# A change to a kernel

A Trainium2 kernel in raw Bass. Each change is traced through the code before it is run; then its result is given, and at the end why.

## The inputs

The reference program's inputs, by name, type and shape:

~~~text
x: float32 [8, 112, 256]
ctx_1024: float32 [8, 375, 256]
mask_BxS2_ff1: float32 [8, 375]
L0_xattn_Wq: float32 [256, 256]
L0_xattn_bq: float32 [256]
L0_xattn_Wk: float32 [256, 256]
L0_xattn_bk: float32 [256]
L0_xattn_Wv: float32 [256, 256]
L0_xattn_bv: float32 [256]
L0_xattn_Wo: float32 [256, 256]
L0_xattn_bo: float32 [256]
L0_ffn_Wg: float32 [256, 8]
L0_ffn_W1: float32 [8, 256, 1024]
L0_ffn_b1: float32 [8, 1024]
L0_ffn_W2: float32 [8, 1024, 256]
L0_ffn_b2: float32 [8, 256]
L1_xattn_Wq: float32 [256, 256]
L1_xattn_bq: float32 [256]
L1_xattn_Wk: float32 [256, 256]
L1_xattn_bk: float32 [256]
L1_xattn_Wv: float32 [256, 256]
L1_xattn_bv: float32 [256]
L1_ffn_W1: float32 [1024, 256]
L1_ffn_b1: float32 [1024]
L1_ffn_W2: float32 [256, 1024]
L1_ffn_b2: float32 [256]
L1_ffn_scale: float32 []
~~~

## The kernel

This version passes the check below. Parts that the changes do not touch are left out, as marked.

~~~python
from contextlib import ExitStack
import numpy as np
import concourse.bass as bass
from concourse import mybir
ALU = mybir.AluOpType
ACT = mybir.ActivationFunctionType
F32 = mybir.dt.float32
BF16 = mybir.dt.bfloat16
I32 = mybir.dt.int32
AX = mybir.AxisListType
P = 128
NB, S, D = 8, 112, 256
S2, KC = 375, 125
NKC = S2 // KC
DT = D // P
H, DK = 16, 16
E, F = 8, 1024
FT = F // P
CAP = NB * S // E
T = NB * S
EPS = 1e-5
HG = 4
UNITS = NKC * (H // HG)
VW = DK + 1
ROWS = 6 * DK
Q_PIECES = (0, 1, 2, 0, 1, 0)
K_PIECES = (0, 1, 0, 1, 0, 2)
RING = 4
PIPE = {
# ... lines 30 to 42 left out
FIRST_K = 3
POOL_K = 2
QW, QCHUNKS, FIRST_Q = 2 * S, NB // 2, 2
Q_UNITS = {7: "QX", 10: "QP", 11: "QS"}
MAX_FROM = 6
POOL_J = 1
GATHER_AHEAD = 3
AT_STEPS = NB + 5
FFN_AT = 8
CTX_FILL = {"C2": 1, "C3": 1, "C4": 4, "C5": 1, "C6": 2}
CTX_BEFORE_EXPERTS = 10
def steps():
    for i in range(-2, NB + 2):
        for u in range(UNITS):
            yield i, u
def max_heads(i, u):
    at = UNITS * i + u - MAX_FROM + 2 * UNITS
    for m in range(at * H // UNITS, (at + 1) * H // UNITS):
        if 0 <= m < NB * H:
            yield divmod(m, H)
def extras(i, u):
    for stage, behind in PIPE[u]:
        first = {"K": FIRST_K, "S": POOL_K, "V": 1}.get(stage[0], 0)
        if first <= i - behind < NB:
            yield stage, i - behind
    if u in Q_UNITS and FIRST_Q <= i + 3 < QCHUNKS:
        yield Q_UNITS[u], i + 3
def combined_in(i):
    return {0: (1, 2), 4: (6, 7)}.get(i, (i + 2,) if i < 4 else ())
# ... lines 72 to 80 left out
MOMENTS, ROWS_DONE = norm_orders()
def build(nc, A):
    out = A["out"]
    with ExitStack() as ctx:
        def sb(name, shape, dt=F32):
            return ctx.enter_context(nc.sbuf_tensor(name, shape, dt))
        def sem(name):
            return ctx.enter_context(nc.semaphore(name))
        k_dram = nc.dram_tensor("k_pieces_dram", (NB, 3, DT * P, S2), BF16).ap()
        q_dram = nc.dram_tensor("q_pieces_dram", (3, DT * P, T), BF16).ap()
        xg_dram = nc.dram_tensor("expert_in_dram", (2 * T, D), F32).ap()
        even_dram = nc.dram_tensor("even_rows_dram", (NB, 2, 4, D), F32).ap()
        eo_dram = nc.dram_tensor("expert_out_dram", (T, D), F32).ap()
        ctxT = sb("ctxT", [P, DT, NB * S2])
        xres = sb("xres", [S, NB, D])
        xn = sb("xn", [S, NB, D])
        xT = sb("xT", [P, DT, T])
        w_in = sb("w_in", [P, 4, DT, D])
# ... lines 99 to 103 left out
        fb1col = sb("fb1col", [P, FT])
# ... lines 105 to 116 left out
        def cut(region, n):
            a = at[0]
            at[0] += n
            assert at[0] <= region.shape[1], (at[0], region.shape)
            return region[:, a:a + n]
# ... lines 122 to 124 left out
        w1f = cut(stackf, DT * F).rearrange("p (k f) -> p k f", k=DT)
        w2f = cut(stackf, FT * D).rearrange("p (f o) -> p f o", f=FT)
# ... lines 127 to 155 left out
        stage = ring[:, 2:4, :].rearrange("p a n -> p (a n)")
# ... lines 157 to 167 left out
        late = ring[:, :, :].rearrange("p a n -> p (a n)")
# ... lines 169 to 174 left out
        maskr = cut(late, NB * S2).rearrange("p (b k) -> p b k", b=NB)
        assert at[0] <= ring.shape[2]
        sc = [cut(late, S2) for _ in range(2)]
        pr = [cut(late, S2) for _ in range(2)]
        pT1 = [cut(late, NKC * S).rearrange("p (c s) -> p c s", c=NKC) for _ in range(2)]
        sm1 = cut(late, 4 * NB).rearrange("p (b j) -> p b j", j=4)
        gT = [cut(late, FT * S).rearrange("p (f s) -> p f s", f=FT) for _ in range(2)]
        at_late = at[0]
        at[0] = 0
        ctx_flat = ctxT[:, :, :].rearrange("p k t -> p (k t)")
        w1b1 = cut(ctx_flat, DT * F).rearrange("p (k f) -> p k f", k=DT)
        w2b1 = cut(ctx_flat, FT * D).rearrange("p (f o) -> p f o", f=FT)
        at[0] = at_late
        def w2_part(w, m, j):
            return w.rearrange("p (r m) (j o) -> p m j r o", m=DT, j=4)[:, m, j]
        w1b = [cut(late, DT * F).rearrange("p (k f) -> p k f", k=DT), w1b1]
        w2b = [w2b0, w2b1]
        even1 = [cut(late, 4 * D).rearrange("p (j d) -> p j d", j=4) for _ in range(2)]
        even2 = [cut(late, 4 * D).rearrange("p (j d) -> p j d", j=4) for _ in range(2)]
        odd = [cut(late, DT * 8).rearrange("p (k j) -> p k j", k=DT) for _ in range(2)]
        outs = [cut(late, D) for _ in range(2)]
        scale_t = sb("scale_t", [P, 1])
        ps = ctx.enter_context(nc.psum_tensor("ps", [P, 8, 512], F32))
        def bank(n):
            return ps[:, n, :]
        filled = [sem(f"bank{n}_filled") for n in range(8)]
        drained = [sem(f"bank{n}_drained") for n in range(8)]
        fills, drains = [0] * 8, [0] * 8
        place = {}
        def filled_at(key):
            n, c, _ = place[key]
            return filled[n], c
        def drained_at(key):
            n, _, c = place[key]
            return drained[n], c
        ld = {n: sem(f"loaded_{n}") for n in
              ("wq", "wk", "wv", "wo", "bias", "wg", "b1", "rows",
               "at1w", "at1rows", "ffnw", "mask", "ffnb1", "scale")}
# ... lines 213 to 247 left out
        mask_ready = sem("mask_terms_ready")
        at_ready = sem("second_scores_ready")
        exp_ready = sem("second_probs_ready")
        xbv_ready = sem("x_plus_bv_ready")
        xb2_ready = sem("x_plus_b2_ready")
        even_written = [sem(f"even_rows_written{n}") for n in range(2)]
        ld_even1 = [sem(f"even_rows_for_w1_loaded{n}") for n in range(2)]
        ld_even2 = [sem(f"even_rows_for_w2_loaded{n}") for n in range(2)]
        w1_ready = sem("w1_of_batch_ready")
        w2_ready = sem("w2_of_batch_ready")
        w2_pool_ready = sem("w2_of_batch_ready_by_gpsimd")
        gelu_ready = sem("gelu_ready")
        stored = [sem(f"out_stored{n}") for n in range(2)]
        dve = sem("dve_step")
        acts = sem("act_step")
# ... lines 263 to 265 left out
        def _(pe):
            def open_bank(key, n, fill=1):
                if drains[n]:
                    pe.wait_ge(drained[n], drains[n])
                fills[n] += fill
                drains[n] += 1
                place[key] = (n, fills[n], drains[n])
                return bank(n)
            def read(key):
                pe.wait_ge(*drained_at(key))
            ring_bank = [0]
            def next_bank(banks):
                ring_bank[0] += 1
                return banks[ring_bank[0] % len(banks)]
            def transpose_x(key, b, n):
                o = open_bank((key, b), n)[:, 0:DT * S].rearrange("p (k s) -> p k s", k=DT)
                for k in range(DT):
                    mm = pe.transpose(o[:, k, :], xn[:, b, k * P:(k + 1) * P], ident[0:S, 0:S])
                mm.then_inc(filled[n], 1)
            def project_k(b, ms, banks):
                pe.wait_ge(ld_ctx[b], 16)
# ... lines 287 to 293 left out
            def turn_x(c, banks):
                pe.wait_ge(xn_ready, 2 * (c + 1))
                for b in (2 * c, 2 * c + 1):
                    transpose_x("XT1", b, next_bank(banks))
# ... lines 298 to 307 left out
            def values(b, c):
                n = next_bank((6, 7))
                o = open_bank(("V", b, c), n)
                for k in range(DT):
                    mm = pe.matmul(o[0:KC, 0:D], ctxT[:, k, b * S2 + c * KC:b * S2 + (c + 1) * KC],
                                   w_in[:, 2, k, :], start=k == 0, stop=k == DT - 1)
                mm.then_inc(filled[n], 1)
# ... lines 315 to 328 left out
            def row_max(b, h):
                n = 2 + h % 2
                o = open_bank(("MX", b, h), n)
                pe.matmul(o[0:S, 0:S2], qstack[0:ROWS, h, b * S:(b + 1) * S], kstack[b % 3][0:ROWS, h, :],
                          start=True, stop=True).then_inc(filled[n], 1)
# ... lines 334 to 451 left out
            def expert_rows(e):
                n = 6 + e % 2
                pe.wait_ge(xe_loaded[e // 4], 16)
                transpose_x("XE", e, n)
# ... lines 456 to 505 left out
            def attend(stage, b):
                s = b % 2
                if stage == 0:
                    pe.wait_ge(xn_ready, ROWS_DONE[3, b])
                    transpose_x("XT3", b, 0)
                elif stage == 1:
                    if b == 0:
                        read("WQK")
                        read("WQKB")
                    read(("XT3", b))
                    o = open_bank(("QK", b), 1)
                    for m in range(DT):
                        for k in range(DT):
                            pe.matmul(o[:, m * S:(m + 1) * S], wqk[:, k, m * P:(m + 1) * P],
                                      xT[:, k, b * S:(b + 1) * S], start=k == 0, stop=k == DT - 1)
                    for k in range(DT):
                        mm = pe.matmul(o[0:S, 2 * S:2 * S + 1], xT[:, k, b * S:(b + 1) * S],
                                       qk_bias[:, DT + k:DT + k + 1], start=k == 0, stop=k == DT - 1)
                    mm.then_inc(filled[1], 1)
                elif stage == 2:
                    read(("QK", b))
                    o = open_bank(("S1", b), 2 + s)
                    for k in range(DT):
                        mm = pe.matmul(o[0:S, 0:S2], qkT[s][:, k, :], ctxT[:, k, b * S2:(b + 1) * S2],
                                       start=k == 0, stop=k == DT - 1)
                    mm.then_inc(filled[2 + s], 1)
                elif stage == 3:
                    pe.wait_ge(exp_ready, b + 1)
                    o = open_bank(("PT", b), 4)
                    for c in range(NKC):
                        mm = pe.transpose(o[0:KC, c * S:(c + 1) * S], pr[s][0:S, c * KC:(c + 1) * KC],
                                          ident[0:S, 0:S])
                    mm.then_inc(filled[4], 1)
                elif stage == 4:
                    read(("PT", b))
                    for c in range(NKC):
                        read(("CV", NKC * b + c))
                    o = open_bank(("O1", b), 6)
                    for c in range(NKC):
                        mm = pe.matmul(o[0:S, 0:D], pT1[s][0:KC, c, :], ctxV[0:KC, NKC * b + c, :],
                                       start=c == 0, stop=c == NKC - 1)
                    mm.then_inc(filled[6], 1)
                elif stage == 5:
                    pe.wait_ge(xn_ready, ROWS_DONE[4, b])
                    transpose_x("XT4", b, 7)
            def ffn(stage, b):
                s = b % 2
                if stage == 1:
                    read(("XT4", b))
                    pe.wait_ge(w1_ready, b + 1)
                    for half in range(2):
                        n = 2 * s + half
                        o = open_bank(("F1", b, half), n)
                        for f in range(4):
                            ft = 4 * half + f
                            for k in range(DT):
                                mm = pe.matmul(o[:, f * S:(f + 1) * S], w1b[s][:, k, ft * P:(ft + 1) * P],
                                               xT[:, k, b * S:(b + 1) * S], start=k == 0, stop=k == DT - 1)
                        mm.then_inc(filled[n], 1)
                elif stage == 2:
                    pe.wait_ge(gelu_ready, FT * (b + 1))
                    pe.wait_ge(w2_ready, b + 1)
                    pe.wait_ge(w2_pool_ready, b + 1)
                    n = 4 + s
                    o = open_bank(("F2", b), n)
                    for ft in range(FT):
                        mm = pe.matmul(o[0:S, 0:D], gT[s][:, ft, :], w2b[s][:, ft, :],
                                       start=ft == 0, stop=ft == FT - 1)
                    mm.then_inc(filled[n], 1)
            for i in range(FFN_AT + NB + 2):
                for stage in (4, 2, 3, 1, 0):
                    if 0 <= i - stage < NB:
                        attend(stage, i - stage)
                for stage in (1, 2):
                    if 0 <= i - FFN_AT - stage < NB:
                        ffn(stage, i - FFN_AT - stage)
                if 0 <= i - 5 < NB:
                    attend(5, i - 5)
        @block.scalar
        def _(act):
            n_act = [0]
            def step(ins):
                n_act[0] += 1
                ins.then_inc(acts, 1)
                act.wait_ge(acts, n_act[0])
            def full(key):
                act.wait_ge(*filled_at(key))
                return bank(place[key][0]), drained[place[key][0]]
            act.dma_start(w_in[:, 1, :, :], A["L0_xattn_Wk"].rearrange("(k p) n -> p k n", p=P)).then_inc(ld["wk"], 16)
            act.dma_start(w_in[:, 0, :, :], A["L0_xattn_Wq"].rearrange("(k p) n -> p k n", p=P)).then_inc(ld["wq"], 16)
            act.dma_start(bcol[:, :, :], A["bias_columns"]).then_inc(ld["bias"], 16)
            act.dma_start(w_in[:, 2, :, :], A["L0_xattn_Wv"].rearrange("(k p) n -> p k n", p=P)).then_inc(ld["wv"], 16)
            act.dma_start(w_in[:, 3, :, :], A["L0_xattn_Wo"].rearrange("(k p) n -> p k n", p=P)).then_inc(ld["wo"], 16)
            act.dma_start(wg[:, :, :], A["L0_ffn_Wg"].rearrange("(k p) n -> p k n", p=P)).then_inc(ld["wg"], 16)
            act.dma_start(browL0[:, :], A["L0_xattn_bo"].partition_broadcast(S)).then_inc(ld["rows"], 16)
            act.dma_start(b1col[:, :, :], A["L0_ffn_b1"]).then_inc(ld["b1"], 16)
            act.dma_start(fb1col[:, :], A["L1_ffn_b1"]).then_inc(ld["ffnb1"], 16)
            def copy_xT(key, b):
                o, free = full((key, b))
                act.activation(xT[:, :, b * S:(b + 1) * S], o[:, 0:DT * S].rearrange("p (k s) -> p k s", k=DT),
                               ACT.Copy).then_inc(free, 1)
            def split_k(b, ms):
                if b >= 2:
# ... lines 609 to 617 left out
                for m in range(DT):
                    act.wait_ge(*drained_at(("K", b, m)))
                act.activation(kp[b % 2][:, 0, :, :], kt[b % 2][:, :, :], ACT.Copy).then_inc(k_high, 1)
            def split_q(c):
# ... lines 622 to 632 left out
            def copy_chunk(c):
                for b in (2 * c, 2 * c + 1):
                    copy_xT("XT1", b)
            def copy_v(b, c):
                if c == 0 and b >= 2:
                    act.wait_ge(pv_units, UNITS * (b - 1))
                o, free = full(("V", b, c))
                act.activation(vones[b % 2][0:KC, c, :, 0:DK],
                               o[0:KC, 0:D].rearrange("p (h w) -> p h w", h=H), ACT.Copy).then_inc(free, 1)
# ... lines 642 to 650 left out
            def exps(b, u):
                w = UNITS * b + u
                o, free = full(("ST", b, u))
                if w >= 3:
                    act.wait_ge(pv_units, w - 2)
                act.activation(pT[w % 3][0:KC, :], o[0:KC, 0:HG * S], ACT.Exp, scale=DK ** -0.5).then_inc(free, 1)
# ... lines 657 to 692 left out
            def copy_context_values(n):
                for _ in range(n):
                    t = chunks_done[0]
                    chunks_done[0] += 1
                    o, free = full(("CV", t))
                    act.activation(ctxV[0:KC, t, :], o[0:KC, 0:D], ACT.Copy).then_inc(free, 1)
# ... lines 699 to 722 left out
            def attend(stage, b):
                s = b % 2
                if stage == 0:
                    copy_xT("XT3", b)
                elif stage == 1:
                    if b == 0:
                        act.wait_ge(*drained_at("WQKB"))
                    if b >= 2:
                        act.wait_ge(*drained_at(("S1", b - 2)))
                    o, free = full(("QK", b))
                    act.activation(tq[s][0:S, :], o[0:S, 2 * S:2 * S + 1], ACT.Identity, bias=bqbk[0:S, :])
                    for m in range(DT):
                        ins = act.activation(qkT[s][:, m, :], o[:, m * S:(m + 1) * S], ACT.Identity,
                                             bias=qk_bias[:, m:m + 1])
                    ins.then_inc(free, 1)
                elif stage == 2:
                    act.wait_ge(at_ready, b + 1)
                    if b >= 2:
                        act.wait_ge(*filled_at(("PT", b - 2)))
                    act.activation(pr[s][0:S, :], sc[s][0:S, :], ACT.Exp, bias=sm1[0:S, b, 1:2],
                                   scale=DK ** -0.5, accum_out=sm1[0:S, b, 2:3]).then_inc(exp_ready, 1)
                elif stage == 3:
                    o, free = full(("PT", b))
                    if b >= 2:
                        act.wait_ge(*filled_at(("O1", b - 2)))
                    act.activation(pT1[s][0:KC, :, :], o[0:KC, 0:NKC * S].rearrange("p (c s) -> p c s", c=NKC),
                                   ACT.Copy).then_inc(free, 1)
                elif stage == 5:
                    copy_xT("XT4", b)
            def gelu(b):
                if b == 0:
                    act.wait_ge(ld["ffnb1"], 16)
                if b >= 2:
                    act.wait_ge(*filled_at(("F2", b - 2)))
                for half in range(2):
                    o, free = full(("F1", b, half))
                    for f in range(4):
                        ft = 4 * half + f
                        act.activation(gT[b % 2][:, ft, :], o[:, f * S:(f + 1) * S], ACT.Gelu,
                                       bias=fb1col[:, ft:ft + 1]).then_inc(gelu_ready, 1)
                    act.wait_ge(gelu_ready, FT * b + 4 * half + 4)
                    act.sem_inc(free, 1)
            o, free = full("WQK")
            act.activation(wqk[:, :, :], o[:, 0:DT * D].rearrange("p (k e) -> p k e", k=DT), ACT.Copy)\
               .then_inc(free, 1)
            o, free = full("WQKB")
            act.activation(qk_bias[:, :], o[:, 0:2 * DT], ACT.Copy)
            act.activation(bqbk[0:S, :], o[0:S, 2 * DT:2 * DT + 1], ACT.Copy).then_inc(free, 1)
            copy_context_values(NB * NKC - chunks_done[0])
            for i in range(FFN_AT + NB + 1):
                for stage in (3, 1, 2, 0):
                    if 0 <= i - stage < NB:
                        attend(stage, i - stage)
                if 0 <= i - FFN_AT - 1 < NB:
                    gelu(i - FFN_AT - 1)
                if 0 <= i - 5 < NB:
                    attend(5, i - 5)
        @block.vector
        def _(v):
            n_dve = [0]
            def step(ins):
                n_dve[0] += 1
                ins.then_inc(dve, 1)
                v.wait_ge(dve, n_dve[0])
            def full(key):
                v.wait_ge(*filled_at(key))
                return bank(place[key][0]), drained[place[key][0]]
            def drained_by_me(key):
                v.wait_ge(*drained_at(key))
            def moments(b):
                step(v.bn_stats(stats[:, b, :], xres[:, b, :]))
                step(v.bn_aggr(mv[:, b, :], stats[:, b, :]))
                v.tensor_scalar(veps[:, b:b + 1], mv[:, b, 1:2], EPS, None, ALU.add).then_inc(var_ready, 1)
            def normalise(norm, b):
                v.wait_ge(rstd_ready, MOMENTS[norm, b])
                v.tensor_scalar(xn[:, b, :], xres[:, b, :], mv[:, b, 0:1], rstd[:, b:b + 1],
                                ALU.subtract, ALU.mult).then_inc(xn_ready, 1)
            def split_k(b):
                v.wait_ge(k_high, b + 1)
                step(v.tensor_tensor(kr[:, :, :], kt[b % 2][:, :, :], kp[b % 2][:, 0, :, :], ALU.subtract))
                step(v.tensor_copy(kp[b % 2][:, 1, :, :], kr[:, :, :]))
                v.tensor_tensor(kp[b % 2][:, 2, :, :], kr[:, :, :], kp[b % 2][:, 1, :, :], ALU.subtract)\
                 .then_inc(k_split, 1)
                v.wait_ge(k_split, b + 1)
# ... lines 807 to 835 left out
            def row_max(b, h):
                o, free = full(("MX", b, h))
                v.tensor_reduce(mneg[:, b % 2, h:h + 1], o[0:S, 0:S2], AX.X, ALU.max, negate=True).then_inc(free, 1)
# ... lines 839 to 913 left out
            def finish(e):
                o, free = full(("DN", e))
                v.wait_ge(ld_b2[e % 2], 16 * (e // 2 + 1))
                if e >= 2:
                    v.wait_ge(eo_stored[e % 2], 16 * (e // 2))
                v.tensor_tensor(eo[e % 2][:, :], o[0:S, 0:D], b2row[e % 2][:, :], ALU.add).then_inc(free, 1)
            for e in range(E):
# ... lines 921 to 923 left out
                for f in range(4):
                    ins = v.tensor_scalar(hid[e % 2][:, 4 + f, :], o[:, f * S:(f + 1) * S],
                                          b1col[:, e, 4 + f:5 + f], 0.0, ALU.add, ALU.max)
                ins.then_inc(free, 1)
                if e:
                    finish(e - 1)
            finish(E - 1)
            def combine(b):
                v.wait_ge(got_rows[b], 16)
                step(v.scalar_tensor_tensor(xres[:, b, :], xn[:, b, :], gate[:, b:b + 1], xres[:, b, :],
                                            ALU.mult, ALU.add))
                moments(b)
            def attend(stage, b):
                s = b % 2
                if stage == 2:
                    o, free = full(("S1", b))
                    v.wait_ge(mask_ready, b + 1)
                    if b >= 2:
                        v.wait_ge(exp_ready, b - 1)
                    v.scalar_tensor_tensor(sc[s][0:S, :], o[0:S, 0:S2], tq[s][0:S, :], maskr[0:S, b, :],
                                           ALU.add, ALU.add).then_inc(free, 1)
                    drained_by_me(("S1", b))
                    step(v.tensor_reduce(sm1[0:S, b, 0:1], sc[s][0:S, :], AX.X, ALU.max, negate=True))
                    v.tensor_scalar(sm1[0:S, b, 1:2], sm1[0:S, b, 0:1], DK ** -0.5, None, ALU.mult)\
                     .then_inc(at_ready, 1)
                elif stage == 4:
                    v.wait_ge(exp_ready, b + 1)
                    step(v.reciprocal(sm1[0:S, b, 3:4], sm1[0:S, b, 2:3]))
                    o, free = full(("O1", b))
                    v.wait_ge(xbv_ready, b + 1)
                    v.scalar_tensor_tensor(xres[:, b, :], o[0:S, 0:D], sm1[0:S, b, 3:4], xres[:, b, :],
                                           ALU.mult, ALU.add).then_inc(free, 1)
                    drained_by_me(("O1", b))
                    moments(b)
            def add_rank_one(which, b):
                s = b % 2
                if which == 1:
                    if b == 0:
                        v.wait_ge(ld["scale"], 16)
                        v.wait_ge(ld["ffnw"], 32)
                    if b >= 2:
                        v.wait_ge(w2_ready, b - 1)
                        v.wait_ge(w2_pool_ready, b - 1)
                        for half in range(2):
                            v.wait_ge(*filled_at(("F1", b - 2, half)))
                    drained_by_me(("XT4", b))
                    step(v.tensor_scalar(odd[s][:, :, :], xT[:, :, b * S + 2:b * S + 18:2], scale_t[:, :], None,
                                         ALU.mult))
                    v.wait_ge(ld_even1[s], 16 * (b // 2 + 1))
                    for k in range(DT):
                        for j in range(4):
                            ins = v.scalar_tensor_tensor(w1b[s][:, k, j * D:(j + 1) * D], even1[s][:, j, :],
                                                         odd[s][:, k, j:j + 1], w1f[:, k, j * D:(j + 1) * D],
                                                         ALU.mult, ALU.add)
                    ins.then_inc(w1_ready, 1)
                else:
                    if b >= 2:
                        v.wait_ge(*filled_at(("F2", b - 2)))
                    v.wait_ge(ld_even2[s], 16 * (b // 2 + 1))
                    for m in range(DT):
                        for j in range(4 - POOL_J):
                            ins = v.scalar_tensor_tensor(w2_part(w2b[s], m, j),
                                                         even2[s][:, j, :].rearrange("p (o r) -> p r o", r=4),
                                                         odd[s][:, m, 4 + j:5 + j], w2_part(w2f, m, j),
                                                         ALU.mult, ALU.add)
                    ins.then_inc(w2_ready, 1)
            def finish_ffn(b):
                o, free = full(("F2", b))
                v.wait_ge(xb2_ready, b + 1)
                if b >= 2:
                    v.wait_ge(stored[b % 2], 16 * (b // 2))
                v.tensor_tensor(outs[b % 2][0:S, :], o[0:S, 0:D], xres[:, b, :], ALU.add).then_inc(free, 1)
            combine(0)
            for i in range(FFN_AT + NB + 2):
                if 0 <= i - 5 < NB:
                    normalise(4, i - 5)
                if i < NB:
                    normalise(3, i)
                for b in combined_in(i):
                    combine(b)
                for stage in (4, 2):
                    if 0 <= i - stage < NB:
                        attend(stage, i - stage)
                j = i - FFN_AT
                if 0 <= j < NB:
                    add_rank_one(1, j)
                if 0 <= j - 1 < NB:
                    add_rank_one(2, j - 1)
                if 0 <= j - 2 < NB:
                    finish_ffn(j - 2)
        @block.gpsimd
        def _(g):
            n_pool = [0]
            def step(ins):
                n_pool[0] += 1
                ins.then_inc(pools, 1)
                g.wait_ge(pools, n_pool[0])
            def root(norm, b):
                g.wait_ge(var_ready, MOMENTS[norm, b])
                g.tensor_tensor(rstd[:, b:b + 1], veps[:, b:b + 1], neghalf[:, b:b + 1], ALU.pow)\
                 .then_inc(rstd_ready, 1)
            def diagonal(ap, base, pattern, cm):
                step(g.affine_select(out=ap, in_=ap, compare_op=ALU.not_equal, fill=1.0, base=base,
                                     pattern=pattern, channel_multiplier=cm))
# ... lines 1028 to 1052 left out
            for i, u in steps():
                for stage, b in extras(i, u):
# ... lines 1055 to 1065 left out
                    elif stage == "D6":
# ... lines 1067 to 1069 left out
                        g.indirect_dma_start(out=xg_dram, out_offset=bass.IndirectOffsetOnAxis(
                            ap=idx_put[:, b:b + 1], axis=0), in_=xn[:, b, :], in_offset=None).then_inc(put, 16)
            g.wait_ge(ld["mask"], 16)
            for b in range(NB):
# ... lines 1074 to 1077 left out
            def plus(b, r, s):
                g.tensor_tensor(xres[:, b, :], xres[:, b, :], browL1[:, r, :], ALU.add).then_inc(s, 1)
            for i in range(NB + GATHER_AHEAD):
                if i < NB:
# ... lines 1082 to 1087 left out
                    g.wait_ge(ld["at1rows"], 32)
                if GATHER_AHEAD + 2 <= i < GATHER_AHEAD + 7:
                    g.wait_ge(xn_ready, ROWS_DONE[3, i - GATHER_AHEAD - 2])
                    plus(i - GATHER_AHEAD - 2, 0, xbv_ready)
            def add_rank_one(b):
                s = b % 2
                g.wait_ge(w1_ready, b + 1)
                if b >= 2:
                    g.wait_ge(*filled_at(("F2", b - 2)))
                g.wait_ge(ld_even2[s], 16 * (b // 2 + 1))
                parts = [(m, j) for m in range(DT) for j in range(4 - POOL_J, 4)]
                for m, j in parts:
                    ins = g.tensor_scalar(w2_part(w2b[s], m, j), even2[s][:, j, :].rearrange("p (o r) -> p r o", r=4),
                                          odd[s][:, m, 4 + j:5 + j], None, ALU.mult)
                step(ins)
                for m, j in parts:
                    ins = g.tensor_tensor(w2_part(w2b[s], m, j), w2_part(w2b[s], m, j), w2_part(w2f, m, j), ALU.add)
                ins.then_inc(w2_pool_ready, 1)
            for i in range(FFN_AT + NB + 1):
                if 5 <= i < NB:
                    g.wait_ge(xn_ready, ROWS_DONE[3, i])
                    plus(i, 0, xbv_ready)
                if 0 <= i - 4 < NB:
                    root(4, i - 4)
                if 0 <= i - 5 < NB:
                    g.wait_ge(xn_ready, ROWS_DONE[4, i - 5])
                    plus(i - 5, 1, xb2_ready)
                if 0 <= i - FFN_AT - 1 < NB:
                    add_rank_one(i - FFN_AT - 1)
        @block.sync
        def _(sp):
            def wait_filled(key):
                sp.wait_ge(*filled_at(key))
            def kp_of(name, **kw):
                return A[name].rearrange("(k p) n -> p k n", p=P)
            def load_ctx(b):
                sp.dma_start(ctxT[:, :, b * S2:(b + 1) * S2],
                             A["ctxT"].rearrange("(k p) t -> p k t", p=P)[:, :, b * S2:(b + 1) * S2])\
                  .then_inc(ld_ctx[b], 16)
# ... lines 1127 to 1134 left out
            def load_b2(e):
                sp.dma_start(b2row[e % 2][:, :], A["L0_ffn_b2"][e].partition_broadcast(S)).then_inc(ld_b2[e % 2], 16)
            for n, (b0, b1) in enumerate(((0, 2), (2, NB))):
                sp.dma_start(xres[:, b0:b1, :], A["x"].rearrange("b s d -> s b d")[:, b0:b1, :]).then_inc(ld_x[n], 16)
# ... lines 1139 to 1142 left out
            def write_k(b):
                sp.wait_ge(k_split, b + 1)
                sp.dma_start(k_dram[b].rearrange("c (m p) k -> p c m k", p=P), kp[b % 2][:, :, :, :])\
                  .then_inc(k_written[b % 2], 16)
            def write_q(c):
                sp.wait_ge(q_split, c + 1)
                sp.dma_start(q_dram.rearrange("c (m p) t -> p c m t", p=P)[:, :, :, c * QW:(c + 1) * QW],
                             qp[c % 2][:, :, :, :]).then_inc(q_written[c % 2], 16)
# ... lines 1151 to 1157 left out
            def stack_q(c):
                sp.wait_ge(q_written[c % 2], 16 * (c // 2 + 1))
                for j, piece in enumerate(Q_PIECES):
                    sp.dma_start(qstack[j * DK:(j + 1) * DK, :, c * QW:(c + 1) * QW],
                                 q_dram[piece].rearrange("(h d) t -> d h t", d=DK)[:, :, c * QW:(c + 1) * QW])\
                      .then_inc(ld_qstack[c], 16)
# ... lines 1164 to 1214 left out
            for half in range(2):
                sp.dma_start(xn[:, 4 * half:4 * half + 4, :],
                             xg_dram[0:T].rearrange("(e c) d -> c e d", e=E)[:, 4 * half:4 * half + 4, :])\
                  .then_inc(xe_loaded[half], 16)
            sp.dma_start(w1f, A["L1_ffn_W1"].rearrange("(k p) f -> p k f", p=P)).then_inc(ld["ffnw"], 16)
            sp.dma_start(w2f, A["L1_ffn_W2"].rearrange("(f p) o -> p f o", p=P)).then_inc(ld["ffnw"], 16)
            for e in range(E):
                wait_filled(("DN", e))
                if e + RING < E:
                    load_expert(e + RING)
                if e == E - RING:
                    sp.dma_start(maskr[0:S, :, :].rearrange("p b k -> p (b k)"),
                                 A["mask"].partition_broadcast(S)).then_inc(ld["mask"], 16)
                sp.wait_ge(*drained_at(("DN", e)))
                if e + 2 < E:
                    load_b2(e + 2)
                sp.dma_start(eo_dram[e * CAP:(e + 1) * CAP, :], eo[e % 2][:, :]).then_inc(eo_stored[e % 2], 16)
            def spread_even_rows(b):
                s = b % 2
                sp.wait_ge(xn_ready, ROWS_DONE[4, b])
                sp.dma_start(even_dram[b].rearrange("w j d -> (w j) d"), xn[1:17:2, b, :]).then_inc(even_written[s], 16)
                sp.wait_ge(even_written[s], 16 * (b // 2 + 1))
                if b >= 2:
                    sp.wait_ge(w1_ready, b - 1)
                sp.dma_start(even1[s].rearrange("p j d -> p (j d)"),
                             even_dram[b, 0].rearrange("j d -> (j d)").partition_broadcast(P)).then_inc(ld_even1[s], 16)
                if b >= 2:
                    sp.wait_ge(w2_ready, b - 1)
                    sp.wait_ge(w2_pool_ready, b - 1)
                sp.dma_start(even2[s].rearrange("p j d -> p (j d)"),
                             even_dram[b, 1].rearrange("j d -> (j d)").partition_broadcast(P)).then_inc(ld_even2[s], 16)
            for b in range(NB + 4):
                if b < NB:
                    spread_even_rows(b)
                if b >= 4:
                    sp.wait_ge(*drained_at(("F2", b - 4)))
                    sp.dma_start(out[b - 4], outs[b % 2][0:S, :]).then_inc(stored[b % 2], 16)
            for n in range(2):
                sp.wait_ge(stored[n], 16 * NB // 2)
BIAS_COLUMNS = ("L0_xattn_bq", "L0_xattn_bk", "L1_xattn_bq", "L1_xattn_bk", "L0_xattn_bv")
_INS = {
    "x": lambda v: v["x"],
    "ctxT": lambda v: v["ctx_1024"].reshape(NB * S2, D).T,
# ... lines 1258 to 1279 left out
def kernel(**inputs):
# ... lines 1281 to 1287 left out
    for name, lay in _INS.items():
        a = _np.ascontiguousarray(lay(given))
        arrays[f"in_{name}"] = a
        aps[name] = nc.dram_tensor(f"in_{name}", a.shape, _mybir.dt.from_np(a.dtype), kind="ExternalInput").ap()
    aps["out"] = nc.dram_tensor("out_dram", (NB, S, D), _mybir.dt.float32, kind="ExternalOutput").ap()
# ... lines 1293 to 1296 left out
~~~

## The check

Each version is built for the chip and then run in the instruction-level simulator with its race detector on. The run must end, and the outputs must be finite and agree with the reference within bounds. A version can fail by a data race, a semaphore race, a deadlock, NaN or inf, wrong values, a read of memory that it has not written, or a refusal by the build. The simulator fills memory that was never written with NaN and refuses most reads of bytes that still belong to an earlier tile.

## Change 1, to the kernel above

~~~diff
--- before.py
+++ after.py
@@ -48,7 +48,15 @@
 POOL_J = 1
 GATHER_AHEAD = 3
 AT_STEPS = NB + 5
-FFN_AT = 8
+FFN_AT = 9
+NPAIR = NB // 2
+def first_of(i):
+    j = i - FFN_AT
+    if j == 0:
+        return 0
+    return (j + 1) // 2 if j > 0 and j % 2 and (j + 1) // 2 < NPAIR else None
+def second_of(i):
+    return i - FFN_AT - 1 if 0 <= i - FFN_AT - 1 < NB else None
 CTX_FILL = {"C2": 1, "C3": 1, "C4": 4, "C5": 1, "C6": 2}
 CTX_BEFORE_EXPERTS = 10
 def steps():
@@ -89,7 +97,8 @@
         k_dram = nc.dram_tensor("k_pieces_dram", (NB, 3, DT * P, S2), BF16).ap()
         q_dram = nc.dram_tensor("q_pieces_dram", (3, DT * P, T), BF16).ap()
         xg_dram = nc.dram_tensor("expert_in_dram", (2 * T, D), F32).ap()
-        even_dram = nc.dram_tensor("even_rows_dram", (NB, 2, 4, D), F32).ap()
+        even_dram = nc.dram_tensor("even_rows_dram", (NB, 4, D), F32).ap()
+        u_dram = nc.dram_tensor("x_by_odd_rows_dram", (NPAIR, 4, 2 * S), F32).ap()
         eo_dram = nc.dram_tensor("expert_out_dram", (T, D), F32).ap()
         ctxT = sb("ctxT", [P, DT, NB * S2])
         xres = sb("xres", [S, NB, D])
@@ -178,20 +187,19 @@
         pr = [cut(late, S2) for _ in range(2)]
         pT1 = [cut(late, NKC * S).rearrange("p (c s) -> p c s", c=NKC) for _ in range(2)]
         sm1 = cut(late, 4 * NB).rearrange("p (b j) -> p b j", j=4)
-        gT = [cut(late, FT * S).rearrange("p (f s) -> p f s", f=FT) for _ in range(2)]
+        gT = [cut(late, FT * 2 * S).rearrange("p (f s) -> p f s", f=FT) for _ in range(2)]
         at_late = at[0]
         at[0] = 0
         ctx_flat = ctxT[:, :, :].rearrange("p k t -> p (k t)")
-        w1b1 = cut(ctx_flat, DT * F).rearrange("p (k f) -> p k f", k=DT)
         w2b1 = cut(ctx_flat, FT * D).rearrange("p (f o) -> p f o", f=FT)
         at[0] = at_late
         def w2_part(w, m, j):
             return w.rearrange("p (r m) (j o) -> p m j r o", m=DT, j=4)[:, m, j]
-        w1b = [cut(late, DT * F).rearrange("p (k f) -> p k f", k=DT), w1b1]
         w2b = [w2b0, w2b1]
-        even1 = [cut(late, 4 * D).rearrange("p (j d) -> p j d", j=4) for _ in range(2)]
+        uT = [cut(late, 2 * S) for _ in range(2)]
+        ubc = [cut(late, 4 * 2 * S).rearrange("p (j s) -> p j s", j=4) for _ in range(2)]
         even2 = [cut(late, 4 * D).rearrange("p (j d) -> p j d", j=4) for _ in range(2)]
-        odd = [cut(late, DT * 8).rearrange("p (k j) -> p k j", k=DT) for _ in range(2)]
+        odd = [cut(late, DT * 4).rearrange("p (k j) -> p k j", k=DT) for _ in range(2)]
         outs = [cut(late, D) for _ in range(2)]
         scale_t = sb("scale_t", [P, 1])
         ps = ctx.enter_context(nc.psum_tensor("ps", [P, 8, 512], F32))
@@ -251,9 +259,12 @@
         xbv_ready = sem("x_plus_bv_ready")
         xb2_ready = sem("x_plus_b2_ready")
         even_written = [sem(f"even_rows_written{n}") for n in range(2)]
-        ld_even1 = [sem(f"even_rows_for_w1_loaded{n}") for n in range(2)]
+        u_ready = sem("x_by_odd_rows_ready")
+        u_written = [sem(f"x_by_odd_rows_written{n}") for n in range(2)]
+        ld_u = [sem(f"x_by_odd_rows_loaded{n}") for n in range(2)]
+        odd_ready = sem("odd_rows_ready")
         ld_even2 = [sem(f"even_rows_for_w2_loaded{n}") for n in range(2)]
-        w1_ready = sem("w1_of_batch_ready")
+        pre_ready = sem("first_layer_sums_ready")
         w2_ready = sem("w2_of_batch_ready")
         w2_pool_ready = sem("w2_of_batch_ready_by_gpsimd")
         gelu_ready = sem("gelu_ready")
@@ -548,39 +559,52 @@
                 elif stage == 5:
                     pe.wait_ge(xn_ready, ROWS_DONE[4, b])
                     transpose_x("XT4", b, 7)
-            def ffn(stage, b):
-                s = b % 2
-                if stage == 1:
+            def by_odd_rows(p):
+                for b in (2 * p, 2 * p + 1):
                     read(("XT4", b))
-                    pe.wait_ge(w1_ready, b + 1)
-                    for half in range(2):
-                        n = 2 * s + half
-                        o = open_bank(("F1", b, half), n)
-                        for f in range(4):
-                            ft = 4 * half + f
-                            for k in range(DT):
-                                mm = pe.matmul(o[:, f * S:(f + 1) * S], w1b[s][:, k, ft * P:(ft + 1) * P],
-                                               xT[:, k, b * S:(b + 1) * S], start=k == 0, stop=k == DT - 1)
-                        mm.then_inc(filled[n], 1)
-                elif stage == 2:
-                    pe.wait_ge(gelu_ready, FT * (b + 1))
-                    pe.wait_ge(w2_ready, b + 1)
-                    pe.wait_ge(w2_pool_ready, b + 1)
-                    n = 4 + s
-                    o = open_bank(("F2", b), n)
-                    for ft in range(FT):
-                        mm = pe.matmul(o[0:S, 0:D], gT[s][:, ft, :], w2b[s][:, ft, :],
-                                       start=ft == 0, stop=ft == FT - 1)
+                n = 5
+                o = open_bank(("U", p), n)
+                for x, b in enumerate((2 * p, 2 * p + 1)):
+                    for k in range(DT):
+                        mm = pe.matmul(o[0:4, x * S:(x + 1) * S], xT[:, k, b * S + 2:b * S + 10:2],
+                                       xT[:, k, b * S:(b + 1) * S], start=k == 0, stop=k == DT - 1)
+                mm.then_inc(filled[n], 1)
+            def first_layer(p):
+                if p == 0:
+                    pe.wait_ge(ld["ffnw"], 32)
+                for b in (2 * p, 2 * p + 1):
+                    read(("XT4", b))
+                for n in range(4):
+                    o = open_bank(("F1", p, n), n)
+                    for f in range(2):
+                        ft = 2 * n + f
+                        for k in range(DT):
+                            mm = pe.matmul(o[:, f * 2 * S:(f + 1) * 2 * S], w1f[:, k, ft * P:(ft + 1) * P],
+                                           xT[:, k, 2 * p * S:2 * (p + 1) * S], start=k == 0, stop=k == DT - 1)
                     mm.then_inc(filled[n], 1)
-            for i in range(FFN_AT + NB + 2):
+            def second_layer(b):
+                p, x = divmod(b, 2)
+                pe.wait_ge(gelu_ready, FT * (p + 1))
+                pe.wait_ge(w2_ready, b + 1)
+                pe.wait_ge(w2_pool_ready, b + 1)
+                n = 4 + x
+                o = open_bank(("F2", b), n)
+                for ft in range(FT):
+                    mm = pe.matmul(o[0:S, 0:D], gT[p % 2][:, ft, x * S:(x + 1) * S], w2b[x][:, ft, :],
+                                   start=ft == 0, stop=ft == FT - 1)
+                mm.then_inc(filled[n], 1)
+            for i in range(FFN_AT + NB + 1):
                 for stage in (4, 2, 3, 1, 0):
                     if 0 <= i - stage < NB:
                         attend(stage, i - stage)
-                for stage in (1, 2):
-                    if 0 <= i - FFN_AT - stage < NB:
-                        ffn(stage, i - FFN_AT - stage)
+                if first_of(i) is not None:
+                    first_layer(first_of(i))
+                if second_of(i) is not None:
+                    second_layer(second_of(i))
                 if 0 <= i - 5 < NB:
                     attend(5, i - 5)
+                if 0 <= i - 7 < NB and i % 2:
+                    by_odd_rows((i - 7) // 2)
         @block.scalar
         def _(act):
             n_act = [0]
@@ -749,19 +773,21 @@
                                    ACT.Copy).then_inc(free, 1)
                 elif stage == 5:
                     copy_xT("XT4", b)
-            def gelu(b):
-                if b == 0:
+            def place_u(p):
+                if p == 0:
+                    act.wait_ge(ld["scale"], 16)
+                if p >= 2:
+                    act.wait_ge(u_written[p % 2], 16 * (p // 2))
+                o, free = full(("U", p))
+                act.activation(uT[p % 2][0:4, :], o[0:4, 0:2 * S], ACT.Copy, scale=scale_t[0:4, :]).then_inc(free, 1)
+            def gelu(p):
+                if p == 0:
                     act.wait_ge(ld["ffnb1"], 16)
-                if b >= 2:
-                    act.wait_ge(*filled_at(("F2", b - 2)))
-                for half in range(2):
-                    o, free = full(("F1", b, half))
-                    for f in range(4):
-                        ft = 4 * half + f
-                        act.activation(gT[b % 2][:, ft, :], o[:, f * S:(f + 1) * S], ACT.Gelu,
-                                       bias=fb1col[:, ft:ft + 1]).then_inc(gelu_ready, 1)
-                    act.wait_ge(gelu_ready, FT * b + 4 * half + 4)
-                    act.sem_inc(free, 1)
+                for ft in range(FT):
+                    if ft % 2 == 0:
+                        act.wait_ge(pre_ready, 4 * p + ft // 2 + 1)
+                    act.activation(gT[p % 2][:, ft, :], gT[p % 2][:, ft, :], ACT.Gelu, bias=fb1col[:, ft:ft + 1])\
+                       .then_inc(gelu_ready, 1)
             o, free = full("WQK")
             act.activation(wqk[:, :, :], o[:, 0:DT * D].rearrange("p (k e) -> p k e", k=DT), ACT.Copy)\
                .then_inc(free, 1)
@@ -773,10 +799,12 @@
                 for stage in (3, 1, 2, 0):
                     if 0 <= i - stage < NB:
                         attend(stage, i - stage)
-                if 0 <= i - FFN_AT - 1 < NB:
-                    gelu(i - FFN_AT - 1)
                 if 0 <= i - 5 < NB:
                     attend(5, i - 5)
+                if 0 <= i - 7 < NB and i % 2:
+                    place_u((i - 7) // 2)
+                if first_of(i) is not None:
+                    gelu(first_of(i))
         @block.vector
         def _(v):
             n_dve = [0]
@@ -955,38 +983,41 @@
                                            ALU.mult, ALU.add).then_inc(free, 1)
                     drained_by_me(("O1", b))
                     moments(b)
-            def add_rank_one(which, b):
+            def add_rank_one_to_sums(p):
+                s = p % 2
+                if p >= 2:
+                    v.wait_ge(*filled_at(("F2", 2 * p - 3)))
+                v.wait_ge(ld_u[s], 16 * (p // 2 + 1))
+                for n in range(4):
+                    o, free = full(("F1", p, n))
+                    for f in range(2):
+                        for x in range(2):
+                            even = (2 * p + x) * S + 1 + 2 * n
+                            ins = v.scalar_tensor_tensor(gT[s][:, 2 * n + f, x * S:(x + 1) * S],
+                                                         ubc[s][:, n, x * S:(x + 1) * S], xT[:, f, even:even + 1],
+                                                         o[:, (2 * f + x) * S:(2 * f + x + 1) * S], ALU.mult, ALU.add)
+                    ins.then_inc(free, 1)
+                    drained_by_me(("F1", p, n))
+                    v.sem_inc(pre_ready, 1)
+            def second_weights(b):
                 s = b % 2
-                if which == 1:
-                    if b == 0:
-                        v.wait_ge(ld["scale"], 16)
-                        v.wait_ge(ld["ffnw"], 32)
-                    if b >= 2:
-                        v.wait_ge(w2_ready, b - 1)
-                        v.wait_ge(w2_pool_ready, b - 1)
-                        for half in range(2):
-                            v.wait_ge(*filled_at(("F1", b - 2, half)))
-                    drained_by_me(("XT4", b))
-                    step(v.tensor_scalar(odd[s][:, :, :], xT[:, :, b * S + 2:b * S + 18:2], scale_t[:, :], None,
-                                         ALU.mult))
-                    v.wait_ge(ld_even1[s], 16 * (b // 2 + 1))
-                    for k in range(DT):
-                        for j in range(4):
-                            ins = v.scalar_tensor_tensor(w1b[s][:, k, j * D:(j + 1) * D], even1[s][:, j, :],
-                                                         odd[s][:, k, j:j + 1], w1f[:, k, j * D:(j + 1) * D],
-                                                         ALU.mult, ALU.add)
-                    ins.then_inc(w1_ready, 1)
-                else:
-                    if b >= 2:
-                        v.wait_ge(*filled_at(("F2", b - 2)))
-                    v.wait_ge(ld_even2[s], 16 * (b // 2 + 1))
-                    for m in range(DT):
-                        for j in range(4 - POOL_J):
-                            ins = v.scalar_tensor_tensor(w2_part(w2b[s], m, j),
-                                                         even2[s][:, j, :].rearrange("p (o r) -> p r o", r=4),
-                                                         odd[s][:, m, 4 + j:5 + j], w2_part(w2f, m, j),
-                                                         ALU.mult, ALU.add)
-                    ins.then_inc(w2_ready, 1)
+                if b == 0:
+                    v.wait_ge(ld["scale"], 16)
+                    v.wait_ge(ld["ffnw"], 32)
+                if b >= 2:
+                    v.wait_ge(w2_pool_ready, b - 1)
+                drained_by_me(("XT4", b))
+                step(v.tensor_scalar(odd[s][:, :, :], xT[:, :, b * S + 10:b * S + 18:2], scale_t[:, :], None, ALU.mult))
+                v.sem_inc(odd_ready, 1)
+                if b >= 2:
+                    v.wait_ge(*filled_at(("F2", b - 2)))
+                v.wait_ge(ld_even2[s], 16 * (b // 2 + 1))
+                for m in range(DT):
+                    for j in range(4 - POOL_J):
+                        ins = v.scalar_tensor_tensor(w2_part(w2b[s], m, j),
+                                                     even2[s][:, j, :].rearrange("p (o r) -> p r o", r=4),
+                                                     odd[s][:, m, j:j + 1], w2_part(w2f, m, j), ALU.mult, ALU.add)
+                ins.then_inc(w2_ready, 1)
             def finish_ffn(b):
                 o, free = full(("F2", b))
                 v.wait_ge(xb2_ready, b + 1)
@@ -994,7 +1025,7 @@
                     v.wait_ge(stored[b % 2], 16 * (b // 2))
                 v.tensor_tensor(outs[b % 2][0:S, :], o[0:S, 0:D], xres[:, b, :], ALU.add).then_inc(free, 1)
             combine(0)
-            for i in range(FFN_AT + NB + 2):
+            for i in range(FFN_AT + NB + 1):
                 if 0 <= i - 5 < NB:
                     normalise(4, i - 5)
                 if i < NB:
@@ -1004,13 +1035,12 @@
                 for stage in (4, 2):
                     if 0 <= i - stage < NB:
                         attend(stage, i - stage)
-                j = i - FFN_AT
-                if 0 <= j < NB:
-                    add_rank_one(1, j)
-                if 0 <= j - 1 < NB:
-                    add_rank_one(2, j - 1)
-                if 0 <= j - 2 < NB:
-                    finish_ffn(j - 2)
+                if first_of(i) is not None:
+                    add_rank_one_to_sums(first_of(i))
+                if 0 <= i - FFN_AT < NB:
+                    second_weights(i - FFN_AT)
+                if second_of(i) is not None:
+                    finish_ffn(second_of(i))
         @block.gpsimd
         def _(g):
             n_pool = [0]
@@ -1091,14 +1121,14 @@
                     plus(i - GATHER_AHEAD - 2, 0, xbv_ready)
             def add_rank_one(b):
                 s = b % 2
-                g.wait_ge(w1_ready, b + 1)
+                g.wait_ge(odd_ready, b + 1)
                 if b >= 2:
                     g.wait_ge(*filled_at(("F2", b - 2)))
                 g.wait_ge(ld_even2[s], 16 * (b // 2 + 1))
                 parts = [(m, j) for m in range(DT) for j in range(4 - POOL_J, 4)]
                 for m, j in parts:
                     ins = g.tensor_scalar(w2_part(w2b[s], m, j), even2[s][:, j, :].rearrange("p (o r) -> p r o", r=4),
-                                          odd[s][:, m, 4 + j:5 + j], None, ALU.mult)
+                                          odd[s][:, m, j:j + 1], None, ALU.mult)
                 step(ins)
                 for m, j in parts:
                     ins = g.tensor_tensor(w2_part(w2b[s], m, j), w2_part(w2b[s], m, j), w2_part(w2f, m, j), ALU.add)
@@ -1112,8 +1142,8 @@
                 if 0 <= i - 5 < NB:
                     g.wait_ge(xn_ready, ROWS_DONE[4, i - 5])
                     plus(i - 5, 1, xb2_ready)
-                if 0 <= i - FFN_AT - 1 < NB:
-                    add_rank_one(i - FFN_AT - 1)
+                if 0 <= i - FFN_AT < NB:
+                    add_rank_one(i - FFN_AT)
         @block.sync
         def _(sp):
             def wait_filled(key):
@@ -1232,23 +1262,35 @@
             def spread_even_rows(b):
                 s = b % 2
                 sp.wait_ge(xn_ready, ROWS_DONE[4, b])
-                sp.dma_start(even_dram[b].rearrange("w j d -> (w j) d"), xn[1:17:2, b, :]).then_inc(even_written[s], 16)
+                sp.dma_start(even_dram[b], xn[9:17:2, b, :]).then_inc(even_written[s], 16)
                 sp.wait_ge(even_written[s], 16 * (b // 2 + 1))
-                if b >= 2:
-                    sp.wait_ge(w1_ready, b - 1)
-                sp.dma_start(even1[s].rearrange("p j d -> p (j d)"),
-                             even_dram[b, 0].rearrange("j d -> (j d)").partition_broadcast(P)).then_inc(ld_even1[s], 16)
                 if b >= 2:
                     sp.wait_ge(w2_ready, b - 1)
                     sp.wait_ge(w2_pool_ready, b - 1)
                 sp.dma_start(even2[s].rearrange("p j d -> p (j d)"),
-                             even_dram[b, 1].rearrange("j d -> (j d)").partition_broadcast(P)).then_inc(ld_even2[s], 16)
-            for b in range(NB + 4):
-                if b < NB:
-                    spread_even_rows(b)
-                if b >= 4:
-                    sp.wait_ge(*drained_at(("F2", b - 4)))
-                    sp.dma_start(out[b - 4], outs[b % 2][0:S, :]).then_inc(stored[b % 2], 16)
+                             even_dram[b].rearrange("j d -> (j d)").partition_broadcast(P)).then_inc(ld_even2[s], 16)
+            def spread_u(p):
+                s = p % 2
+                sp.wait_ge(*drained_at(("U", p)))
+                sp.dma_start(u_dram[p], uT[s][0:4, :]).then_inc(u_written[s], 16)
+                sp.wait_ge(u_written[s], 16 * (p // 2 + 1))
+                if p >= 2:
+                    sp.wait_ge(pre_ready, 4 * (p - 1))
+                sp.dma_start(ubc[s].rearrange("p j s -> p (j s)"),
+                             u_dram[p].rearrange("j s -> (j s)").partition_broadcast(P)).then_inc(ld_u[s], 16)
+            def store(b):
+                sp.wait_ge(*drained_at(("F2", b)))
+                sp.dma_start(out[b], outs[b % 2][0:S, :]).then_inc(stored[b % 2], 16)
+            spread_even_rows(0)
+            spread_even_rows(1)
+            spread_u(0)
+            for b in range(NB + 1):
+                if b % 2 == 0 and b // 2 + 1 < NPAIR:
+                    spread_u(b // 2 + 1)
+                if b + 2 < NB:
+                    spread_even_rows(b + 2)
+                if b >= 1:
+                    store(b - 1)
             for n in range(2):
                 sp.wait_ge(stored[n], 16 * NB // 2)
 BIAS_COLUMNS = ("L0_xattn_bq", "L0_xattn_bk", "L1_xattn_bq", "L1_xattn_bk", "L0_xattn_bv")
~~~

### Trace

1. The diff, hunk by hunk.
 - Constants: `FFN_AT` 8→9, `NPAIR` = 4, new `first_of`, `second_of`.
 - DRAM: `even_dram` becomes (8,4,256); new `u_dram` (4,4,224).
 - SBUF: `gT` doubles; `w1b`, `even1` go; `uT`, `ubc` arrive; `odd` shrinks; `w2b1` moves to the start of `ctx_flat`.
 - Semaphores: `w1_ready`, `ld_even1` go; `u_ready`, `u_written`, `ld_u`, `odd_ready`, `pre_ready` arrive.
 - PE: `by_odd_rows` (bank 5), `first_layer` (banks 0–3), `second_layer` (banks 4, 5).
 - ACT: `place_u`; `gelu` in place on `gT`.
 - Vector: `add_rank_one_to_sums`, `second_weights`.
 - Pool: `odd_ready` replaces `w1_ready`; index `j`; add one trip earlier relative to `FFN_AT`, so still i=b+9.
 - SP: only rows 9..15 spread; `spread_u`; new store order.

2. Algebra. The old W1 was `w1f` plus even row j times scaled odd row j in column block j. The new sum is x·`w1f` + U_j[s]·even_j. U uses `b * S + 2:b * S + 10:2`, rows 2, 4, 6, 8, the old odd j=0..3. Column tile `2*n+f` is block j=n, half f; the scalar is `xT[:, f, even:even+1]` with even row 1+2n, the right row and half. The scale enters once, in `place_u`. For W2, old `4 + j` meant rows 10..16; `b * S + 10:b * S + 18:2` gives those four. `xn[9:17:2]` is the old second half. The values agree.

3. Shapes. F1: two groups of 224 columns, 448 ≤ 512; vector reads at `(2*f+x)*S`, ending at 448. The groups in a bank run one after the other, so a later `start` disturbs no open sum. U: out [4,112] twice. The vector operation has `ubc` in SBUF and one PSUM tensor, within the one-PSUM-input rule the Trainium skill's PSUM page states. `ubc` holds 4·224 = 896, matching `u_dram[p]` flattened.

4. Space. Old tail: gT 1792, w1b 2048, even1 2048, even2 2048, odd 32, outs 512 = 8480 floats. New: gT 3584, uT 448, ubc 1792, even2 2048, odd 16, outs 512 = 8400. It shrinks by 80 floats. Four net semaphores more; the total is partly unseen, and the growth is small.

5. Does the moved `w2b1` overwrite live context? It covers flat columns 0..2047, k=0, batches 0–5. Its last readers are the CV matmuls, before the attention loop, and S1. The first write is `second_weights(1)` at vector i=10, after `add_rank_one_to_sums(1)` waited on F1(1), which PE issued after S1(7) of i=9. Pool waits `odd_ready` ≥ 2, raised later still on vector. PE matmuls complete in order, so both writers are behind the reads.

6. New late regions against expert weights. `uT` is first written after U(0) is filled, far behind the expert matmuls on PE. SP writes `ubc` and `even2` after its loop's `wait_filled(("DN", e))`. Vector writes `gT` after F1. The hidden cuts before `gT` keep their offsets.

7. Can `gT` be overwritten early? For p=2 vector waits F2(`2 * p - 3`)=F2(1), and F2(0) precedes it on PE; p=3 waits F2(3). The wait removed from `gelu` is thus carried by vector, since `gelu(p)` waits `pre_ready` 4p+1..4p+4. Each `pre_ready` increment follows `drained_by_me(("F1", p, n))`, so the last vector write of tile pair n has completed. PE then waits `gelu_ready` 8(p+1).

8. The U path. PE reads XT4(2p), XT4(2p+1) drained; ACT waits `ld["scale"]` and U; SP waits `drained_at(("U", p))`, writes DRAM, waits `u_written` in full, broadcasts; vector waits `ld_u`. Reuse: p=2 on ACT waits `u_written[0]` ≥ 16; SP for p=2 waits `pre_ready` 4, p=3 waits 8, exactly all readers of pairs 0 and 1. Each slot's DMA semaphore has one transfer in flight. The multiplier `scale_t[0:4, :]` is a [4,1] pointer; the Trainium skill's ScalarE page allows pointer scales, though whether the builder takes one with `ACT.Copy` is not spelled out there.

9. `odd` and removed waits. `second_weights(b)` no longer waits `w2_ready` ≥ b-1. Pool's reads are covered by `w2_pool_ready` ≥ b-1. Vector's own: `finish_ffn(b-2)` at i=b+8 waited F2(b-2), and PE had waited `w2_ready` b-1 before that. The RAW on `odd` is closed by `step`, and Pool's by `sem_inc(odd_ready)` after it. The `scale` and `ffnw` waits remain for b=0, and `first_layer(0)` has its own `ffnw` wait for `w1f`.

10. PSUM sharing. Bank 5 alternates U(0), U(1), F2(1), U(2), F2(3), U(3), F2(5), F2(7). ACT drains U, vector drains F2, and `open_bank` waits all prior drains, so the mixed increments are ordered. Banks 0–3 pass from XT3, QK, S1 to F1 likewise.

11. Deadlock, first trips. i=7: U(0) needs XT4(0), XT4(1), from i=5, 6. i=9: PE issues F1(0) into four free banks, then XT4(4), then U(1); ACT does `place_u(1)` before `gelu(0)`; vector runs sums(0) with `ld_u[0]`, which SP sends after even(0), even(1), with no wait on later work. SP does `spread_u(1)` before even(2), so `w2_ready` ≥ 1 does not block `ld_u[1]`. i=10: F1(1) waits drains of F1(0) from vector i=9; F2(0) waits gelu 8, w2 1, Pool 1, all from i=9.

12. Middle trip. i=11: F2(1), then U(2) waits F2(1) drained by vector i=11, whose `second_weights(2)` needs even(2): `w2_ready` 1, Pool 1, available. i=12: sums(2) needs `spread_u(2)`, behind even(3) (`w2_ready` 2, i=10) and store(0) (i=10). `finish_ffn(2)` needs `stored[0]` 16 from store(0). F2(2) needs gelu 16 from ACT i=10.

13. Last trips. i=14: sums(3) needs `spread_u(3)` behind even(5) (`w2_ready` 4, i=12) and store(2) (i=12). i=16: `second_weights(7)` needs even(7), wanting `w2_ready` 6 from i=14. i=17: F2(7), `finish_ffn(7)` wants `stored[1]` 48 from store(5). `range(FFN_AT + NB + 1)` includes 17. SP's last store is 7 at b=8; each `stored` reaches 64.

14. Left-out lines hide the `scale` load, `w2b0` and `stackf` origins. `w2b0` is written no earlier than before on vector (i=9) and later on Pool.

15. Weighing: no fault stands. The riskiest access is the broadcast into `ubc` and its reuse, closed by `sp.wait_ge(pre_ready, 4 * (p - 1))` and `v.wait_ge(ld_u[s], ...)`; the residue is the pointer scale with `Copy`. The version is expected to pass.

Verdict before the run: it passes the check (chance of passing: 84 in 100).

### Result

The version passed the check. It also gave the right result on a Trainium2 chip.

## Why change 1 passed

A near version deadlocked:

~~~text
DeadlockException: Deadlock detected!
simulate(): machine quiescent with 14 timeline(s) still parked — deadlock:
  Core 0: DVE waits for SP, SP waits for DVE.
  Core 0: DVE is stuck at I-4672 (EventSemaphore, just before kernel.py:996): x_by_odd_rows_loaded1 (Sem204) is 0 and must be >= 16. SP I-5433 (DMACopy, kernel.py:1279) would add 16, but comes 6 instructions after I-5421, where SP is stuck; 1 more instruction would add to it.
  Core 0: SP is stuck at I-5421 (DMAC
~~~

From that version to this one:

~~~diff
--- before.py
+++ after.py
@@ -1284,10 +1284,12 @@
             spread_even_rows(0)
             spread_even_rows(1)
-            for b in range(NB):
-                if b % 2 == 0:
-                    spread_u(b // 2)
+            spread_u(0)
+            for b in range(NB + 1):
+                if b % 2 == 0 and b // 2 + 1 < NPAIR:
+                    spread_u(b // 2 + 1)
                 if b + 2 < NB:
                     spread_even_rows(b + 2)
-                store(b)
+                if b >= 1:
+                    store(b - 1)
             for n in range(2):
                 sp.wait_ge(stored[n], 16 * NB // 2)
~~~

The riskiest place is the cycle between SP's queue and the vector loop. `first_of(10)` is 1, so in trip i=10 vector runs `add_rank_one_to_sums(1)`, with its `v.wait_ge(ld_u[s], 16 * (p // 2 + 1))`, before `finish_ffn(0)`. That makes `ld_u[1]` a precondition for draining F2(0).

The near version issued `spread_u(1)` only at b=2, after `store(0)` and `store(1)`. Its message has DVE stuck with `x_by_odd_rows_loaded1` at 0 of 16 and SP stuck at a DMACopy ahead of the one that would add 16. The printed message breaks off there; that copy is likely `store(0)`, which waits for `drained_at(("F2", 0))`, raised only by `finish_ffn(0)` later in vector's program.

This version issues `spread_u(b // 2 + 1)` first in the trips b=0, 2 and 4 and delays stores to `store(b - 1)`. So `spread_u(1)` precedes even(2) and every store. `spread_u(2)` stands behind even(3) and `store(0)`, both served by vector's trip 10, while its reader is in trip 12. `spread_u(3)` stands behind even(5) and `store(2)`, served in trip 12, for trip 14.

The deciding rule comes from the code: each engine's stream runs in order, so a load that vector needs must not stand behind a store that needs vector's later work. The message shows the cycle.

The trace in hindsight. The forecast was right. Steps 11 to 13 decided it, by walking SP's order against vector's trips. Step 11 clears `ld_u[1]` only of even(2)'s wait and does not name `store(0)`, the likely blocker in the near version; the stores enter in steps 12 and 13.

Step 11 is false in "F1(0) into four free banks". At i=9 PE has just issued S1(7) into bank 3, and F1(0) for n=3 waits for its drain. Vector's `attend(2, 7)` gives it earlier in the same trip, so the conclusion stands.

Step 8's doubt over `scale=scale_t[0:4, :]` with `ACT.Copy` is settled by the accepted build and the right result on the chip. PE's CV matmuls (step 5) and the origin of `w2b0` (step 14) lie in left-out lines; the printed `copy_context_values` call ahead of ACT's loop supports the former, and step 14's timing of the writes to `w2b0` follows from printed code.

To carry over. When a change adds a broadcast load to an in-order DMA queue that also stores results, list for each load the trip in which its consumer waits, and check that no store or load queued before it needs, directly or through another engine, work that the consumer's engine does only after that wait.
